# A change to a kernel

A Trainium2 kernel in Tile. Each change is traced through the code before it is run; then its result is given, and at the end why.

## The inputs

The reference program's inputs, by name, type and shape:

~~~text
L0_attn_inputs: float32 [16, 256, 128]
L0_attn_Wq: float32 [128, 32]
L0_attn_Wk: float32 [128, 32]
L0_attn_Wvdown: float32 [128, 32]
L0_attn_Wvup: float32 [32, 128]
L0_ffn_w_gate: int32 [384, 128]
L0_ffn_w_up: int32 [384, 128]
L0_ffn_w_down: int32 [128, 384]
L1_attn_Wq: float32 [4, 128, 128]
L1_attn_Wk: float32 [4, 128, 128]
L1_attn_Wv: float32 [4, 128, 128]
L1_attn_Wo: float32 [4, 128, 128]
L1_attn_bo: float32 [4, 128]
L1_attn_ln1_g: float32 [4, 128]
L1_attn_ln1_b: float32 [4, 128]
L1_attn_W1: float32 [4, 128, 512]
L1_attn_b1: float32 [4, 512]
L1_attn_W2: float32 [4, 512, 128]
L1_attn_b2: float32 [4, 128]
L1_attn_ln2_g: float32 [4, 128]
L1_attn_ln2_b: float32 [4, 128]
L1_ffn_phi: float32 [128, 64, 32]
L1_ffn_W: float32 [64, 128, 128]
L1_ffn_b: float32 [64, 128]
L2_attn_Wq: float32 [128, 128]
L2_attn_Wk: float32 [128, 128]
L2_attn_Wv: float32 [128, 128]
L2_attn_Wo: float32 [128, 128]
L2_ffn_w1: float32 [128, 512]
L2_ffn_b1: float32 [512]
L2_ffn_w2: float32 [512, 128]
L2_ffn_b2: float32 [128]
L3_attn_in_proj_w: float32 [128, 512]
L3_attn_conv_w: float32 [256, 4]
L3_attn_conv_b: float32 [256]
L3_attn_B_proj_w: float32 [128, 1024]
L3_attn_C_proj_w: float32 [128, 1024]
L3_attn_dt_bias: float32 [16]
L3_attn_A_log: float32 [16]
L3_attn_D_param: float32 [16]
L3_attn_out_proj_w: float32 [256, 128]
L3_attn_resid_mix_m: float32 [2, 128]
L3_attn_mamba_scale: float32 [128]
L3_attn_m_fc_w: float32 [128, 512]
L3_attn_m_proj_w: float32 [512, 128]
L3_attn_m_mlp_scale: float32 [128]
L3_attn_resid_mix_a: float32 [2, 128]
L3_attn_q_w: float32 [128, 128]
L3_attn_k_w: float32 [128, 32]
L3_attn_v_w: float32 [128, 32]
L3_attn_o_w: float32 [128, 128]
L3_attn_q_gain: float32 [16]
L3_attn_attn_scale: float32 [128]
L3_attn_a_fc_w: float32 [128, 512]
L3_attn_a_proj_w: float32 [512, 128]
L3_attn_a_mlp_scale: float32 [128]
L3_ffn_gate_w: float32 [128, 8]
L3_ffn_w1: float32 [8, 128, 512]
L3_ffn_w2: float32 [8, 512, 128]
~~~

## The kernel

This version passes the check below. Parts that the changes do not touch are left out, as marked.

~~~python
import math
from contextlib import ExitStack, contextmanager
import numpy as np
import concourse.bass as bass
import concourse.tile as tile
from concourse import mybir
from concourse._compat import with_exitstack
F32 = mybir.dt.float32
I32 = mybir.dt.int32
BF16 = mybir.dt.bfloat16
AF = mybir.ActivationFunctionType
ALU = mybir.AluOpType
AX = mybir.AxisListType
PSUM = bass.MemoryType.PSUM
NB, SEQ, P, D = 16, 256, 128, 128
NG, NT, GT = 8, 4, 512
BANKS = {"mm": 2, "s": 2, "o": 2, "t": 2}
MAMBA_BANKS = {"s": 6, "o": 2, "mm": "s", "t": "s"}
LAST_BANKS = {"s": 5, "sum": 2, "xin": 1, "mm": "s", "t": "s"}
ONE_RING = {"s": 8, "mm": "s", "t": "s"}
RING_BANKS = {"s": 7, "o": 1, "mm": "s", "t": "s"}
NEG = -(2.0**100)
SCAN_HEADS = [8 * c + 2 * j + u for c in range(2) for u in range(2) for j in range(4)]
LN_EPS = 1e-5
RMS_EPS = float(np.finfo(np.float32).eps)
class Pack:
    def __init__(self):
        self.parts, self.at, self.n = [], {}, 0
    def add(self, name, a):
        a = np.asarray(a)
        a = a.reshape(a.shape[0], -1)
        self.at[name] = (self.n, a.shape[1])
        self.n += a.shape[1]
        self.parts.append(a)
    def array(self):
        return np.ascontiguousarray(np.concatenate(self.parts, axis=1))
def rows_to_partitions(w):
    w = np.asarray(w)
    return w.reshape(-1, P, w.shape[1]).transpose(1, 0, 2)
def heads_padded(w):
    out = np.zeros((D, 4, 32), w.dtype)
    out[:, :, :16] = w.reshape(D, 4, 16)
    return out.reshape(D, 128)
def constants():
# ... lines 45 to 52 left out
    c.add("iota", np.tile((p % 64).astype(f), (P, 1)))
# ... lines 54 to 62 left out
    for name, fn in (("cos", np.cos), ("sin", np.sin)):
        c.add(name, np.tile(fn(ang).astype(f).reshape(2, P, 4).transpose(1, 0, 2), (1, 2, 1)))
    return c
def attention_constants():
    p = np.arange(P) % 32
    c = Pack()
    c.add("sel", ((p[:, None] < 12) & (p[:, None] % 4 == np.arange(4)[None, :])).astype(np.float32))
    c.add("rows", np.tile((p[:, None] < 12).astype(np.float32), (1, P)))
    return c
# ... lines 72 to 141 left out
def idle(n):
    for _ in range(n):
        yield
def bc(ap, axis, n):
    ap = ap.unsqueeze(axis)
    shape = list(ap.shape)
    shape[axis] = n
    return ap.to_broadcast(shape)
class Ctx:
    def __init__(self, tc, const, work, psum):
        self.tc, self.nc = tc, tc.nc
        self.c, self.work, self.psum = const, work, psum
        self.turn = 0
        self.banks = {}
        self.cb = {}
    def t(self, shape, tag, bufs=None, pool=None, dt=F32):
        return (pool or self.work).tile(list(shape), dt, tag=tag, name=tag, bufs=bufs)
    def ps(self, tag):
        if isinstance(self.banks[tag], str):
            tag = self.banks[tag]
        return self.psum.tile([P, 512], F32, tag=tag, name="ps_" + tag, bufs=self.banks[tag])
    def interleave(self, steps, depth, lead, order=1):
        steps, active = list(steps), []
        leads = [lead] * len(steps) if isinstance(lead, int) else list(lead)
        while steps or active:
            if steps and len(active) < depth and (not active or active[-1][1] >= active[-1][2]):
                active.append([steps.pop(0), 0, leads.pop(0)])
            for a in active[::order]:
                a[1] += 1
                if next(a[0], self) is self:
                    active.remove(a)
    def copy(self, out, in_):
        self.turn += 1
        if self.turn % 2:
            self.nc.vector.tensor_copy(out, in_)
        else:
            self.nc.scalar.copy(out, in_)
    def rsqrt(self, out, in_, scale, eps):
        n = int(np.prod(in_.shape[1:]))
        g = self.nc.gpsimd
        g.tensor_scalar(out, in_, scale, eps, ALU.mult, ALU.add)
        g.tensor_tensor(out, out, self.mhalf[:, :n], ALU.pow)
    def stats(self, src, kept=""):
        v = self.nc.vector
        bufs = 1 if kept else 6
        st = self.t([P, NT, 6], "ln_st", 3)
        mv = self.t([P, NT, 2], "ln_mv" + kept, bufs)
        for k in range(NT):
            v.bn_stats(out=st[:, k, :], in_=src[:, k, :])
        for k in range(NT):
            v.bn_aggr(out=mv[:, k, :], in_=st[:, k, :])
        rs = self.t([P, NT], "ln_rs" + kept, bufs)
        self.rsqrt(rs, mv[:, :, 1], 1.0, LN_EPS)
        return mv, rs
    def normed(self, out, src, mv, rs):
        for k in range(NT):
            self.nc.vector.tensor_scalar(
                out[:, k, :], src[:, k, :], mv[:, k, 0:1], rs[:, k : k + 1], ALU.subtract, ALU.mult
            )
    def stats_nb(self, src, kept=None):
        mv, rs = self.stats(src)
        g = self.nc.gpsimd
        nb, to = kept or (self.t([P, NT], "ln_nb", 6), rs)
        g.tensor_scalar(nb, mv[:, :, 0], -1.0, None, ALU.mult)
        g.tensor_tensor(nb, nb, rs, ALU.mult)
        if kept:
            g.tensor_copy(to, rs)
        return nb, to
    def normed_act(self, out, src, nb, rs):
        for t in range(NT):
            self.nc.scalar.activation(
                out[:, t, :], src[:, t, :], AF.Identity, bias=nb[:, t : t + 1], scale=rs[:, t : t + 1]
            )
    def norm_to(self, out, src, wait=1):
        mv, rs = self.stats(src)
        for _ in range(wait):
            yield
        self.normed(out, src, mv, rs)
    def norm(self, src, tag, bufs=2, wait=1):
        out = self.t([P, NT, D], tag, bufs)
        yield from self.norm_to(out, src, wait)
        return out
    def residual(self, x, y, wait=1):
        n = yield from self.norm(y, "ln_y", 2, wait)
        self.nc.gpsimd.tensor_tensor(x, x, n, ALU.add)
    def rmsnorm(self, src, tag, bufs=2, wait=0):
# ... lines 228 to 232 left out
        rs = self.t([P, NT], "rms_rs", 3)
# ... lines 234 to 239 left out
    def transposed_ps(self, src, cols=slice(0, D)):
        out = self.ps("t")
        n = cols.stop - cols.start
        for k in range(NT):
            self.nc.tensor.transpose(out[:n, k * P : (k + 1) * P], src[:, k, cols], self.c["ident"])
        return out
    def transposed(self, src, tag, bufs=2, cols=slice(0, D)):
        n = cols.stop - cols.start
        ps = self.transposed_ps(src, cols)
        out = self.t([n, GT], tag, bufs)
        self.copy(out, ps[:n, :])
        return out
    def mm(self, out, lhsT, rhs, start=True, stop=True):
        self.nc.tensor.matmul(out, lhsT=lhsT, rhs=rhs, start=start, stop=stop, skip_group_check=True)
    def tokens_ps(self, xT, w):
        out = self.ps("mm").rearrange("p (t d) -> p t d", t=NT)
        xs = [xT] if len(xT.shape) == 2 else [xT[:, k, :] for k in range(xT.shape[1])]
        ws = [w] if len(w.shape) == 2 else [w[:, k, :] for k in range(w.shape[1])]
        for k in range(NT):
            for j, (a, b) in enumerate(zip(xs, ws, strict=True)):
                self.mm(out[:, k, :], a[:, k * P : (k + 1) * P], b, j == 0, j == len(xs) - 1)
        return out
    def tokens(self, xT, w, tag, bufs=2):
        ps = self.tokens_ps(xT, w)
        out = self.t([P, NT, D], tag, bufs)
        self.copy(out, ps)
        return out
    def attention_pools(self):
# ... lines 268 to 279 left out
        with self.tc.tile_pool(name="att", bufs=1) as pool:
# ... lines 281 to 284 left out
    def variants(self, src, tag):
        nc, mask = self.nc, self.c["head8"]
        out = self.t([P, 4, GT], tag, 2)
        for v in (0, 1):
            nc.scalar.activation(out[:, v, :], src, AF.Copy, scale=mask[:, v : v + 1])
        nc.gpsimd.tensor_tensor(out[:, 2:4, :], bc(src, 1, 2), bc(mask[:, 2:4], 2, GT), ALU.mult)
        return out
    def values_put(self, g, v, src):
        to = self.vm[g % 2][:, :, v, :].rearrange("p t (r n) -> p t r n", r=4)
        lo = 16 * (v % 2)
        self.nc.scalar.copy(to[:, :, :, lo : lo + 8], src)
    def turns(self, items):
        now = 0
        items = [[start, 0, steps] for start, steps in items]
        while items:
            for item in items[:]:
                for _ in range(min(3, now - item[0] + 1 - item[1])):
                    item[1] += 1
                    if next(item[2], self) is self:
                        items.remove(item)
                        break
            now += 1
    def attention_stage(self, head, early, first, tail, beside=iter(())):
        got = [{} for _ in range(NG)]
        heads = [head(g, got[g]) for g in range(NG)]
        for _ in range(first):
            next(heads[0])
        self.attention_pools()
        for _ in heads[0]:
            pass
        def batch(g, b):
            yield from self.attention(g, b, got[g])
            if b == 1:
                yield from tail(g, got[g]["yT"])
        items = [(12 * g + 6 * b, batch(g, b)) for g in range(NG) for b in range(2)]
        items = items[::-1] + [(12 * g - early, heads[g]) for g in range(1, NG)] + [(9, beside)]
        with self.tc.manual_schedule():
            self.turns(items)
# ... lines 323 to 417 left out
    def blocks_transposed(self, e, n, tag):
        tp = self.ps("t")
        for j in range(n):
            self.nc.tensor.transpose(tp[:, j * P : (j + 1) * P], e[:, j * P : (j + 1) * P], self.c["ident"])
        out = self.t([P, 512], tag, 3)
        self.nc.vector.tensor_copy(out[:, : n * P], tp[:, : n * P])
        return out
    def mlp_hidden(self, xT, w1, func, b1=None, bufs=2):
        out = self.t([P, 4, GT], "mlp_h", bufs)
        for f in range(4):
            ps = self.ps("s")
            self.mm(ps, w1[:, f * P : (f + 1) * P], xT)
            bias = 0.0 if b1 is None else b1[:, f : f + 1]
            self.nc.scalar.activation(out[:, f, :], ps, func, bias=bias)
        return out
# ... lines 433 to 456 left out
    def by_feature(src, tag):
        ps = k.transposed_ps(src)
        out = k.t([P, GT], tag, 2)
        nc.scalar.copy(out, ps)
        return out
    def scores(qk, b):
        s = k.ps("s")
        k.mm(s, ident, negs, True, False)
        for t in range(2):
            q = qk[0][:, (2 * b + t) * P : (2 * b + t + 1) * P]
            k.mm(s[:, t * SEQ : (t + 1) * SEQ], q, qk[1][:, b * SEQ : (b + 1) * SEQ], False, t == 1)
        return s
# ... lines 469 to 481 left out
    def weights(sc, nm):
        e = k.t([P, 512], "e", 4)
        sm = k.t([P, 2], "sm", 6)
        for t in range(2):
            sl = slice(t * SEQ, (t + 1) * SEQ)
            nc.scalar.activation(
                e[:, sl], sc[:, sl], AF.Exp, bias=nm[:, t : t + 1], scale=-scale, accum_out=sm[:, t : t + 1]
            )
        return e, sm
    def weights_T(e):
        tp = k.ps("s")
        for j in range(4):
            nc.tensor.transpose(tp[:, j * P : (j + 1) * P], e[:, j * P : (j + 1) * P], k.c["ident"])
        eT = k.t([P, 512], "eT", 3)
        nc.scalar.copy(eT, tp)
        return eT
    def product(eT, val, b):
        ps = k.ps("s")
        for t in range(2):
            for kb in range(2):
                at = (2 * t + kb) * P
                k.mm(ps[:, t * D : (t + 1) * D], eT[:, at : at + P], val[:, 2 * b + kb, :], kb == 0, kb == 1)
        return ps
    def divided(o, ps, sm, b):
        v.reciprocal(sm, sm)
        to = o[:, 2 * b : 2 * b + 2, :]
        v.tensor_tensor(to, ps[:, : 2 * D].rearrange("p (t d) -> p t d", t=2), bc(sm, 2, D), ALU.mult)
    def group(g):
        nb, rs = k.stats_nb(x[g])
# ... lines 511 to 546 left out
        mv, rs = k.stats(o)
# ... lines 548 to 551 left out
        nb, rs = k.stats_nb(x[g])
# ... lines 553 to 583 left out
        mv, rs = k.stats(y)
# ... lines 585 to 588 left out
        nb, rs = k.stats_nb(x[g])
# ... lines 590 to 603 left out
def rest_of_l0(k, x, z, y):
    yield from k.residual(x, y)
    yield
    nb, rs = k.stats_nb(x)
    yield
    k.normed_act(z, x, nb, rs)
# ... lines 610 to 624 left out
    def ffn(i, g):
        late = i == 3 and g in k.over
        yield from l1_ffn(k, z[g], ws[i], rows[f"b2{i}"], xn[g] if late else z[g])
        if i == 3 and not late:
            yield
            yield from k.residual(x[g], z[g])
            yield
            yield from then(g)
# ... lines 633 to 637 left out
    def beside(a, b):
        for _ in a:
            next(b, k)
            yield
    steps[0] = beside(steps[0], rest_of_l0(k, x[NG - 1], z[NG - 1], y7))
    k.interleave(steps, 5, leads, -1)
def l1_norm_T(k, z, g, b):
    xn = yield from k.norm(z, "xn")
    ps = k.transposed_ps(xn)
    out = k.t([P, GT], "xT", 2)
    k.nc.scalar.activation(out, ps, AF.Identity, bias=b, scale=g)
    return out
def l1_ffn(k, z, w, b2, out):
    hT = yield from l1_norm_T(k, z, w["ln2_g"], w["ln2_b"])
    k.nc.gpsimd.tensor_tensor(z, z, bc(b2, 1, NT), ALU.add)
# ... lines 653 to 663 left out
def l1_mix(k, z, w, bo, n, hT=None):
# ... lines 665 to 668 left out
    tiles = lambda b: [slice((2 * b + t) * P, (2 * b + t + 1) * P) for t in range(2)]
# ... lines 670 to 700 left out
    for b in range(2):
# ... lines 702 to 707 left out
        for h, s in enumerate(ss):
            s = s[:, : 3 * P].rearrange("p (j n) -> p j n", j=3)
            k.mm(s[:, 0:3:2, :], ident, bc(negmask, 1, 2), False, True)
            v.tensor_reduce(mx[:, b, :, h, 16], s, AX.X, ALU.max, negate=True)
        v.tensor_tensor(mx[:, b, 1, :, 16], mx[:, b, 1, :, 16], mx[:, b, 2, :, 16], ALU.min)
        if b == 0:
            nc.scalar.activation(q, q, AF.Exp)
            v.scalar_tensor_tensor(ke, ke, 1.0, kr, ALU.min, ALU.add)
        yield
    q2T = k.t([P, GT], "q2T", 2)
# ... lines 718 to 729 left out
    cps = k.ps("mm")[:, : 3 * 65].rearrange("p (u n) -> p u n", u=3)
    first = slice(0, 64)
    for u, t, rows, start, stop in (
        (0, 0, first, True, True), (1, 0, slice(0, P), True, True), (2, 0, slice(0, P), True, False), (2, 1, first, False, True)
    ):
        for b, r in enumerate(halves):
            k.mm(cps[r, u, :], ke[rows, 2 * b + t, :], lin[rows, 2 * b + t, :], start, stop)
    den = k.t([P, 3], "den", 2)
    v.tensor_scalar(den, cps[:, :, 64], 1e-6, None, ALU.add)
    v.reciprocal(den, den)
    at = ctx[:, 1:4, 0:64]
# ... lines 741 to 744 left out
    for b in range(2):
# ... lines 746 to 751 left out
        e = k.t([P, 4, 3, P], "e", 3)
        for h, s in enumerate(ss):
            nc.scalar.activation(e[:, h].rearrange("p j n -> p (j n)"), s[:, : 3 * P], AF.Exp)
        for j in (0, 2):
            nc.gpsimd.affine_select(
                e[:, :, j, :], e[:, :, j, :], [[0, 4], [1, P]], ALU.is_ge, 0.0, base=0, channel_multiplier=-1
            )
        es.append(e)
        yield
    o = k.ps("o")
    for b, e in enumerate(es):
        (_, q1), both = tiles(b), slice(2 * b * P, (2 * b + 2) * P)
        for h, r in enumerate(heads):
            k.mm(o[r, both], val[:, 2 * b, h, :], e[:, h, 0:2, :], b == 0, False)
        for h, r in enumerate(heads):
            k.mm(o[r, q1], val[:, 2 * b + 1, h, :], e[:, h, 2, :], False, b == 1)
    oT = k.t([P, GT], "oT", 1)
# ... lines 769 to 775 left out
    rec = k.t([P, 2, NT, 4], "rec", 2)
    for b, ol in enumerate(ols):
        ts = slice(2 * b, 2 * b + 2)
        v.reciprocal(rec[:, 1, ts], ol[:, :, 64:68])
# ... lines 780 to 800 left out
def soft_inputs(k, x, pool):
    xs = k.dram.tile([P, NG, NT, D], F32, tag="xs", name="xs")
    xn = [pool.tile([P, NT, D], F32, tag=f"mxn{g}", name=f"mxn{g}") for g in range(NG)]
    def fill(g):
        k.nc.sync.dma_start(out=xs[:, g], in_=x[g])
        nb, rs = k.stats_nb(x[g])
        yield
        k.normed_act(xn[g], x[g], nb, rs)
    return xs, xn, fill
def soft_end(k, x, xs, rt, back):
    v, gp = k.nc.vector, k.nc.gpsimd
    k.nc.sync.dma_start(out=back, in_=xs)
    st = k.t([P, NT, 6], "ln_st", 3)
    mv = k.t([P, NT, 2], "ln_mv", 6)
    for t in range(NT):
        v.bn_stats(out=st[:, t, :], in_=x[:, t, :])
    for t in range(NT):
        v.bn_aggr(out=mv[:, t, :], in_=st[:, t, :])
    rs = k.t([P, NT], "ln_rs", 6)
    gp.tensor_tensor(rs, mv[:, :, 1], rt, ALU.mult)
    gp.tensor_tensor(rs, rs, rt, ALU.mult)
    k.rsqrt(rs, rs, 1.0, LN_EPS)
    gp.tensor_tensor(rs, rs, rt, ALU.mult)
    yield from idle(2)
    k.normed(x, x, mv, rs)
    gp.tensor_tensor(x, back, x, ALU.add)
def stage_soft_moe(k, x, w, wdram, bdram, xn, xs, fill):
    nc, v = k.nc, k.nc.vector
    ident = k.c["ident"]
    phi = w["phi"]
# ... lines 831 to 843 left out
    def biases():
        left = k.t([P, 16 * D], "mdisp", 3)
        nc.gpsimd.memset(left, 0.0)
        for i in range(3):
            nc.sync.dma_start(out=left[32 * i : 32 * i + 4, :], in_=bdram)
        nc.gpsimd.tensor_copy(bias, left)
        for i in (1, 2):
            for at in (slice(32, 64), slice(64, P))[i - 1 :]:
                nc.gpsimd.tensor_tensor(left[at, :], left[at, :], bias[at, :], ALU.subtract)
                nc.gpsimd.tensor_copy(bias[at, :], left[at, :])
    def late(g):
        y = k.t([P, NT, D], "slT", 3)
        yield from k.norm_to(y, xn[g])
        nc.gpsimd.tensor_tensor(x[g], x[g], y, ALU.add)
        yield
        yield from fill(g)
    def logits(n):
        lg = lgs[n % 2]
        part = k.t([P, 2, NB], "mpart", 2)
        for b in range(NB):
# ... lines 864 to 869 left out
            nc.scalar.copy(lg[:, :, b, :], ps)
            v.tensor_reduce(part[:, :, b], ps, AX.X, ALU.max)
            yield
        new = k.t([P, 2, NB], "mtop", 4)
        v.tensor_tensor(new, top[-1], part, ALU.max)
        f = fade[n] = k.t([P, 2, NB], "mfade", 3)
        v.tensor_tensor(f, top[-1], new, ALU.subtract)
# ... lines 877 to 880 left out
    def slots(n):
        lg = lgs[n % 2]
        disp, rest = {}, []
        def maxima(c, t):
            src = lg[:, t, :, c * P : (c + 1) * P]
            e = disp[c, t] = k.t([P, NB, P], "mdisp", 3)
            m = k.t([P, P], "mm", 1)
            v.tensor_tensor(e[:, 0:8, :], src[:, 0:8, :], src[:, 8:16, :], ALU.max)
            v.tensor_tensor(e[:, 0:4, :], e[:, 0:4, :], e[:, 4:8, :], ALU.max)
            v.tensor_tensor(e[:, 0:2, :], e[:, 0:2, :], e[:, 2:4, :], ALU.max)
            v.tensor_tensor(m, e[:, 0, :], e[:, 1, :], ALU.max)
            v.tensor_tensor(e, src, bc(m, 1, NB), ALU.subtract)
            nc.scalar.activation(e, e, AF.Exp)
        def weights(c, t):
            e = disp[c, t]
            s = k.t([P, 4, P], "msum", 1)
            v.tensor_tensor(s, e[:, 0:4, :], e[:, 4:8, :], ALU.add)
            for i in (8, 12):
                v.tensor_tensor(s, s, e[:, i : i + 4, :], ALU.add)
            for i in (2, 1):
                v.tensor_tensor(s[:, 0:i, :], s[:, 0:i, :], s[:, i : 2 * i, :], ALU.add)
            r = k.t([P, P], "mrec", 1)
            v.reciprocal(r, s[:, 0, :])
            v.tensor_tensor(e, e, bc(r, 1, NB), ALU.mult)
        def inputs(c, half):
            out = k.t([P, 8, P], "slT", 3)
            for q in range(2):
                ps = k.ps("mm").rearrange("p (b n) -> p b n", b=4)
                for i in range(4):
                    b = 8 * half + 4 * q + i
                    for t in range(2):
                        g, at = tile_of(b, t)
                        k.mm(ps[:, i, :], xn[g][:, at, :], disp[c, t][:, b, :], t == 0, t == 1)
                nc.scalar.copy(out[:, 4 * q : 4 * q + 4, :], ps)
            return out
        def experts(c, half, slT):
            pss = [k.ps("mm") for _ in range(2)]
            at = (2 * n + c) * D
            for ps in pss:
                k.mm(ps, quarter, bc(bias[:, at : at + D], 1, 4), True, False)
            for q, ps in enumerate(pss):
                for i in range(4):
                    for e in range(4):
# ... lines 924 to 971 left out
    def share(n):
        lg = lgs[n % 2]
        got = k.t([P, 2, NB], "mgot", 2)
        f = fade[n]
        for b in range(NB):
# ... lines 977 to 991 left out
            for t in range(2):
                g, at = tile_of(b, t)
                if n:
                    v.scalar_tensor_tensor(x[g][:, at, :], x[g][:, at, :], f[:, t, b : b + 1], ps[:, t, 0:D], ALU.mult, ALU.add)
                else:
                    v.tensor_copy(x[g][:, at, :], ps[:, t, 0:D])
            nc.scalar.copy(got[:, :, b], ps[:, :, D])
# ... lines 999 to 1006 left out
    def end(g, f, got):
# ... lines 1008 to 1010 left out
        v.tensor_tensor(r, r, got[:, :, bs], ALU.add)
        rt = k.over[g] if g in k.over else k.t([P, NT], "mendt", 3)
        v.reciprocal(rt.rearrange("p (b t) -> p t b", b=2), r)
        if g in k.over:
# ... lines 1015 to 1020 left out
    for n in range(-2, blocks):
        parts = [
            share(n) if n >= 0 else None,
            logits(n + 2) if n + 2 < blocks else None,
            slots(n + 1) if 0 <= n + 1 < blocks else None,
        ]
        if n == -2:
# ... lines 1028 to 1031 left out
        while parts:
            done = [p for p in parts[:] if next(p, k) is k]
            parts = [p for p in parts if p not in done]
def stage_l2_attn(k, x, w, xs, decays):
    nc, v = k.nc, k.nc.vector
    def beside():
        for g, rt in k.over.items():
            yield from soft_end(k, x[g], xs[:, g], rt, k.t([P, NT, D], "back", 1))
            yield
        yield from decays
    def head(g, got):
        yield
        if g == 0:
            xn = k.t([P, NT, D], "xn", 1)
            k.normed_act(xn, x[g], *k.kept)
            yield from idle(3)
        else:
            xn = yield from k.norm(x[g], "xn", 1, 2)
            yield
        ps = k.transposed_ps(xn)
        xT = k.t([P, GT], "xT", 2)
        nc.scalar.copy(xT, ps)
        yield from idle(2)
        ps = k.ps("mm")
        k.mm(ps, w["wk"], xT)
        got["kT"] = k.t([P, GT], "kT", 3)
        nc.scalar.copy(got["kT"], ps)
        yield
        ps = k.ps("mm")
        k.mm(ps, w["wq"], xT)
        got["qT"] = k.t([P, GT], "qT", 2)
        v.tensor_scalar(got["qT"], ps, 8.0**-0.5, None, ALU.mult)
        yield
        got["km"] = k.variants(got["kT"], "km")
        yield from idle(6)
        got["qm"] = k.variants(got["qT"], "qm")
        yield from idle(2)
        ps = k.tokens_ps(xT, w["wv"]).rearrange("p t (r v d) -> p t r v d", r=4, v=4)
        for n in range(4):
            k.values_put(g, n, ps[:, :, :, n, :])
        yield
    def tail(g, yT):
        yield
        ps = k.tokens_ps(yT, w["wo"])
        y = k.t([P, NT, D], "y", 2)
        nc.scalar.copy(y, ps)
        yield
        yield from k.residual(x[g], y, 2)
    k.attention_stage(head, 10, 4, tail, beside())
def l2_ffn(k, x, w, b2):
    v = k.nc.vector
    mv, rs = k.stats(x)
    yield
    xn = k.t([P, NT, D], "n", 3)
    k.normed(xn, x, mv, rs)
    yield
    ps = k.transposed_ps(xn)
    xT = k.t([P, GT], "nT", 3)
    k.nc.scalar.copy(xT, ps)
    yield
    h = k.t([P, 4, GT], "mlp_h", 1)
    for n in range(4):
        ps = k.ps("s")
        k.mm(ps, w["w1"][:, n * P : (n + 1) * P], xT)
        k.nc.scalar.activation(h[:, n, :], ps, AF.Gelu, bias=w["b1"][:, n : n + 1])
        if n % 2:
            yield
    ps = k.tokens_ps(h, w["w2"].rearrange("p (c n) -> p c n", c=4))
    yield
    y = k.t([P, NT, D], "y", 2)
    v.tensor_tensor(y, ps, bc(b2, 1, NT), ALU.add)
    yield
    mv, rs = k.stats(y)
    yield from idle(2)
    k.normed(y, y, mv, rs)
    k.nc.gpsimd.tensor_tensor(x, x, y, ALU.add)
    yield
def l3_decays(k, rows, lm, pool):
    nc, v = k.nc, k.nc.vector
    e = k.t([P, 16], "sp_e", 1, pool)
    nc.scalar.activation(e, rows["dt_bias"], AF.Abs)
# ... lines 1113 to 1126 left out
    dt = k.t([P, 16], "dt", 1, pool)
    v.scalar_tensor_tensor(dt, rows["dt_bias"], 0.0, acc, ALU.max, ALU.add)
    a = k.t([P, 16], "sp_a", 1, pool)
    nc.scalar.activation(a, rows["A_log"], AF.Exp)
    v.scalar_tensor_tensor(a, a, -1.0, dt, ALU.mult, ALU.mult)
    yield
    for h in range(16):
        nc.scalar.activation(lm[:, h, :], k.c["diff"], AF.Exp, scale=a[:, h : h + 1])
        yield from idle(3)
        for at in (0, SEQ):
# ... lines 1137 to 1139 left out
        yield
def l3_values(k, g, xm, w, got):
    nc, v = k.nc, k.nc.vector
    xv = k.scan_val[g % 2]
    sq = k.t([P, NT, D], "rms_sq", 2)
    nc.gpsimd.tensor_tensor(sq, xm, xm, ALU.mult)
    yield
    ss = k.t([P, NT], "rms_ss", 3)
    v.tensor_reduce(ss, sq, AX.X, ALU.add)
    rs = k.t([P, NT], "rms_rs", 3)
    k.rsqrt(rs, ss, 1.0 / D, RMS_EPS)
    yield
    n = k.t([P, NT, D], "n", 3)
    v.tensor_tensor(n, xm, bc(rs, 2, D), ALU.mult)
    ps = k.transposed_ps(xm)
    got["xmT"] = k.t([P, GT], "xmT", 2)
    nc.scalar.copy(got["xmT"], ps)
    yield
    ps = k.transposed_ps(n)
    nT = k.t([P, GT], "nT", 3)
    nc.scalar.copy(nT, ps)
    yield
    win = w["in"]
    pads = []
    for c in range(2):
        ps = k.ps("mm")
        k.mm(ps, win[:, c * P : (c + 1) * P], nT)
        pad = k.t([P, 2, SEQ + 3], "pad", 2)
        nc.gpsimd.memset(pad[:, :, 0:3], 0.0)
        nc.scalar.copy(pad[:, :, 3:], ps.rearrange("p (b n) -> p b n", b=2))
        pads.append(pad)
    yield
    val = got["val"] = k.t([P, 2, GT], "val", 2)
    gate = got["gate"] = k.t([P, 2, GT], "gate", 2)
    for c, pad in enumerate(pads):
        tap = lambda j, c=c: w["convw"][:, 4 * c + j : 4 * c + j + 1]
        acc = val[:, c, :]
        acc2 = acc.rearrange("p (b n) -> p b n", b=2)
        v.tensor_scalar(acc2, pad[:, :, 3:], tap(3), w["convb"][:, c : c + 1], ALU.mult, ALU.add)
        for j in range(3):
            v.scalar_tensor_tensor(acc2, pad[:, :, j : j + SEQ], tap(j), acc2, ALU.mult, ALU.add)
        yield
        nc.scalar.activation(acc, acc, AF.Silu)
        ps = k.ps("mm")
        k.mm(ps, win[:, (2 + c) * P : (3 + c) * P], nT)
        nc.scalar.activation(gate[:, c, :], ps, AF.Silu)
        yield
        ps = k.ps("t")
        for t in range(NT):
            nc.tensor.transpose(ps[:, t * P : (t + 1) * P], val[:, c, t * P : (t + 1) * P], k.c["ident"])
        src = ps.rearrange("p (t i u d) -> p t i u d", t=NT, i=4, u=2)
        for u in range(2):
            nc.scalar.copy(xv[:, :, 8 * c + u : 8 * c + 8 : 2, 16 * u : 16 * u + 16], src[:, :, :, u, :])
    yield
def l3_scan(k, g, xm, w, lm, got):
    nc, v = k.nc, k.nc.vector
    xv = k.scan_val[g % 2]
    pairs = []
    def project(j):
        out = []
        for name in "BC":
            ps = k.ps("mm")
            k.mm(ps, w[name][:, j * P : (j + 1) * P], got["xmT"])
            s = k.t([P, GT], name + "T", 4)
            nc.scalar.copy(s, ps)
            out.append(s)
        pairs.append(out)
    for j in range(2):
        project(j)
        yield
    val, gate = got["val"], got["gate"]
    ms, y = [], None
    for t in range(10):
        if t < 8:
            n, new = SEQ * (t % 2), []
            for i in range(2):
                B, C = pairs[2 * (t // 2) + i]
                ss = [k.ps("s") for _ in range(2)]
                for hh, s in enumerate(ss):
                    r = slice(64 * hh, 64 * hh + 64)
                    k.mm(s[:, 0:SEQ], B[r, n : n + P], C[r, n : n + SEQ], True, False)
                for hh, s in enumerate(ss):
                    r = slice(64 * hh, 64 * hh + 64)
                    k.mm(s[:, SEQ : SEQ + P], B[r, n + P : n + SEQ], C[r, n + P : n + SEQ], False, True)
                for hh, s in enumerate(ss):
                    m = k.t([P, SEQ + P], "scan", 10)
                    v.tensor_tensor(m, s[:, : SEQ + P], lm[:, SCAN_HEADS[4 * (t // 2) + 2 * i + hh], :], ALU.mult)
                    new.append(m)
        if t in (5, 9):
            yc = val[:, t // 8, :]
            v.scalar_tensor_tensor(yc, yc, w["D"][:, t // 8 : t // 8 + 1], y, ALU.mult, ALU.add)
            nc.gpsimd.tensor_tensor(yc, yc, gate[:, t // 8, :], ALU.mult)
        if 0 < t < 9:
            if t in (1, 5):
                y = k.ps("o")
            last, n = t - 1, SEQ * ((t - 1) % 2)
            for kb in range(2):
                to = slice(n + kb * P, n + SEQ)
                for j, m in enumerate(ms):
                    k.mm(
                        y[32 * j : 32 * j + 32, to],
                        xv[:, 2 * (last % 2) + kb, SCAN_HEADS[4 * (last // 2) + j], :],
                        m[:, kb * SEQ : (kb + 2) * P],
                        last % 4 == 0 and kb == 0,
                        last % 4 == 3 and kb == 1,
                    )
        if t < 6:
            project(t + 2)
        ms = new
        yield
    ps = k.tokens_ps(val, w["out"].rearrange("p (c n) -> p c n", c=2))
    yield
    v.tensor_tensor(xm, ps, xm, ALU.add)
    yield
def scaled(k, w, row):
    w = w.rearrange("p (c n) -> p c n", n=D)
    k.nc.vector.tensor_tensor(w, w, bc(row, 1, w.shape[1]), ALU.mult)
def l3_mid_mlp(k, x, fc, proj):
    nc, v = k.nc, k.nc.vector
    sq = k.t([P, NT, D], "rms_sq", 2)
    nc.gpsimd.tensor_tensor(sq, x, x, ALU.mult)
    yield
    ss = k.t([P, NT], "rms_ss", 3)
    v.tensor_reduce(ss, sq, AX.X, ALU.add)
    rs = k.t([P, NT], "rms_rs", 3)
    k.rsqrt(rs, ss, 1.0 / D, RMS_EPS)
    yield from idle(2)
    n = k.t([P, NT, D], "n", 3)
    v.tensor_tensor(n, x, bc(rs, 2, D), ALU.mult)
    yield
    ps = k.transposed_ps(n)
    nT = k.t([P, GT], "nT", 3)
    nc.scalar.copy(nT, ps)
    yield
    h = k.t([P, 4, GT], "mlp_h", 1)
    for i in range(4):
        ps = k.ps("s")
        k.mm(ps, fc[:, i * P : (i + 1) * P], nT)
        nc.scalar.activation(h[:, i, :], ps, AF.Relu)
        nc.scalar.activation(h[:, i, :], h[:, i, :], AF.Square)
        if i % 2:
            yield
    ps = k.tokens_ps(h, proj.rearrange("p (c n) -> p c n", c=4))
    yield
    v.tensor_tensor(x, ps, x, ALU.add)
    yield
def l3_rotated(k, xa, w, bufs=1, pool=None):
    nc, v = k.nc, k.nc.vector
    sq = k.t([P, NT, D], "rms_sq", min(bufs, 2))
    nc.gpsimd.tensor_tensor(sq, xa, xa, ALU.mult)
    yield from idle(3)
    ss = k.t([P, NT], "rms_ss", 3)
    v.tensor_reduce(ss, sq, AX.X, ALU.add)
    rs = k.t([P, NT], "rms_rs", 3)
    k.rsqrt(rs, ss, 1.0 / D, RMS_EPS)
    yield from idle(2)
    n = k.t([P, NT, D], "n", bufs)
    v.tensor_tensor(n, xa, bc(rs, 2, D), ALU.mult)
    yield
    ps = k.transposed_ps(n)
    nT = k.t([P, GT], "nT", bufs)
    nc.scalar.copy(nT, ps)
    yield from idle(2)
    qkv = k.t([P, NT, 288], *(("gate", 2) if pool else ("qkv", 1)))
    for t in range(NT):
        ps = k.ps("mm")
        k.mm(ps[:, :288], nT[:, t * P : (t + 1) * P], w["qkv"])
        nc.scalar.copy(qkv[:, t, :], ps[:, :288])
        if t % 2:
            yield
    qk = qkv[:, :, 0:256].rearrange("p t (h d) -> p t h d", d=8)
    sq = k.t([P, NT, 256], *(("val", 2) if pool else ("sq", 1)))
    tmp = sq.rearrange("p t (h d) -> p t h d", d=8)
    nc.gpsimd.tensor_tensor(tmp, qk, qk, ALU.mult)
    vs = k.t([P, NT, 32], "vs", 1 if pool else 2, pool)
    nc.gpsimd.tensor_copy(vs, qkv[:, :, 256:288])
    yield from idle(3)
    ss = k.t([P, NT * 32], "ss", 2)
    v.tensor_reduce(ss, sq.rearrange("p t (h d) -> p (t h) d", d=8), AX.X, ALU.add)
    v.tensor_scalar(ss, ss, 1.0 / 8, RMS_EPS, ALU.mult, ALU.add)
    yield
    nc.scalar.activation(ss, ss, AF.Sqrt)
    yield
    v.reciprocal(ss, ss)
    yield from idle(2)
    v.tensor_tensor(qk, qk, bc(ss.rearrange("p (t h) -> p t h", t=NT), 3, 8), ALU.mult)
    yield
    x1, x2 = qk[:, :, :, 0:4], qk[:, :, :, 4:8]
    trig = {n: bc(k.c[n].rearrange("p (t d) -> p t d", t=NT), 2, 32) for n in ("cos", "sin")}
    rot = k.t([P, NT, 256], "rot", 1, pool)
    r4 = rot.rearrange("p t (h d) -> p t h d", d=8)
    nc.gpsimd.tensor_tensor(r4[:, :, :, 0:4], x1, trig["cos"], ALU.mult)
    nc.gpsimd.tensor_tensor(r4[:, :, :, 4:8], x2, trig["cos"], ALU.mult)
    yield
    v.tensor_tensor(tmp[:, :, :, 0:4], x2, trig["sin"], ALU.mult)
    v.tensor_tensor(tmp[:, :, :, 4:8], x1, trig["sin"], ALU.mult)
    yield from idle(2)
    v.tensor_tensor(r4[:, :, :, 0:4], r4[:, :, :, 0:4], tmp[:, :, :, 0:4], ALU.add)
    v.tensor_tensor(r4[:, :, :, 4:8], r4[:, :, :, 4:8], tmp[:, :, :, 4:8], ALU.subtract)
    return rot, vs
def l3_gqa(k, xa, w, gain, first):
    nc, v = k.nc, k.nc.vector
    def head(g, got):
        if g == 0:
            yield
            rot, vs = first
        else:
            rot, vs = yield from l3_rotated(k, xa[g], w)
        yield
        ps = k.transposed_ps(rot, slice(P, 2 * P))
        got["kT"] = k.t([P, GT], "kT", 3)
        nc.scalar.copy(got["kT"], ps)
        yield
        got["qT"] = k.t([P, GT], "qT", 2)
        v.tensor_scalar(got["qT"], k.transposed_ps(rot, slice(0, P)), gain, 1.0 / math.sqrt(8.0), ALU.mult, ALU.mult)
        yield
        got["km"] = k.variants(got["kT"], "km")
        yield from idle(6)
        for t in range(NT):
            src = vs[:, t, :].rearrange("p (r d) -> p r d", r=4)
            to = k.vm[g % 2][:, t].rearrange("p v (r n) -> p v r n", r=4)
            for u in range(2):
                nc.scalar.copy(to[:, u::2, :, 16 * u : 16 * u + 8], bc(src, 1, 2))
        yield from idle(2)
        got["qm"] = k.variants(got["qT"], "qm")
        yield
    def tail(g, yT):
        yield
        ps = k.tokens_ps(yT, w["o"])
        y = k.t([P, NT, D], "y", 2)
        nc.scalar.copy(y, ps)
        yield
        nc.gpsimd.tensor_tensor(xa[g], xa[g], y, ALU.add)
        yield
    k.attention_stage(head, 26, 1, tail)
def stage_trunk(k, x, l2, b2, w, rows, lm, xm, first, pool):
    nc, v = k.nc, k.nc.vector
    mix_m, mix_a = rows["resid_mix_m"], rows["resid_mix_a"]
    msum = k.t([P, D], "msum", 1)
    k.scan_val = [k.t([P, NT, 16, 32], f"scan_val{i}", 1) for i in range(2)]
    got = [{} for _ in range(NG)]
    def before(g):
        yield from l2_ffn(k, x[g], l2, b2)
        if g == 0:
            nc.gpsimd.tensor_tensor(msum, mix_m[:, 0:D], mix_m[:, D : 2 * D], ALU.add)
        got[g]["norm"] = k.stats(x[g], f"_{g}")
        yield from idle(3)
        n0 = k.t([P, NT, D], "y", 2)
        k.normed(n0, x[g], *got[g]["norm"])
        nc.gpsimd.tensor_tensor(xm[g], n0, bc(msum, 1, NT), ALU.mult)
        if g < 2:
            nc.gpsimd.memset(k.scan_val[g], 0.0)
        if g == 0:
            scaled(k, w["out"], rows["mamba_scale"])
            scaled(k, w["mproj"], rows["m_mlp_scale"])
            scaled(k, w["o"], rows["attn_scale"])
            scaled(k, w["aproj"], rows["a_mlp_scale"])
        yield
        yield from l3_values(k, g, xm[g], w, got[g])
    def behind(g):
        yield from l3_mid_mlp(k, xm[g], w["mfc"], w["mproj"])
        n0 = k.t([P, NT, D], "y", 2)
        k.normed(n0, x[g], *got[g]["norm"])
        nc.gpsimd.tensor_tensor(n0, n0, bc(mix_a[:, D : 2 * D], 1, NT), ALU.mult)
        yield from idle(2)
        v.tensor_tensor(xm[g], xm[g], bc(mix_a[:, 0:D], 1, NT), ALU.mult)
        nc.gpsimd.tensor_tensor(xm[g], xm[g], n0, ALU.add)
        yield
    def rotate():
        first.extend((yield from l3_rotated(k, xm[0], w, 3, pool)))
    at = [23 + 8 * g for g in range(NG)]
    items = [(at[g] - 2, l3_scan(k, g, xm[g], w, lm, got[g])) for g in range(NG)]
    items += [(at[g] + 12, behind(g)) for g in range(NG)]
    items += [(at[g] - 23, before(g)) for g in range(NG)][::-1]
    with k.tc.manual_schedule():
        k.turns(items + [(at[-1] - 5, rotate())])
def stage_last(k, x, xm, w, xn, probs, out):
    nc, v = k.nc, k.nc.vector
    ident, ones = k.c["ident"], k.c["ones"]
    ne, cap, nb = 8, 64, 4
    iota = k.c["iota"].rearrange("p (e c) -> p e c", e=2)
    slots, sums = {}, {}
    def normed(out, src, mv, rs):
        nb = k.t([P, NT], "ln_nb", 3)
        nc.gpsimd.tensor_scalar(nb, mv[:, :, 0], -1.0, None, ALU.mult)
        nc.gpsimd.tensor_tensor(nb, nb, rs, ALU.mult)
        yield from idle(2)
        for t in range(NT):
            nc.scalar.activation(
                out[:, t, :], src[:, t, :], AF.Identity, bias=nb[:, t : t + 1], scale=rs[:, t : t + 1]
            )
    def last(g):
        xg = xm[g]
        sq = k.t([P, NT, D], "rms_sq", 2)
        nc.gpsimd.tensor_tensor(sq, xg, xg, ALU.mult)
        yield
        ss = k.t([P, NT], "rms_ss", 3)
        v.tensor_reduce(ss, sq, AX.X, ALU.add)
        rs = k.t([P, NT], "rms_rs", 3)
        k.rsqrt(rs, ss, 1.0 / D, RMS_EPS)
        yield from idle(2)
# ... lines 1441 to 1459 left out
        v.tensor_tensor(y, y, xg, ALU.add)
        mv, rs = k.stats(y)
        yield from idle(2)
        k.normed(y, y, mv, rs)
        nc.gpsimd.tensor_tensor(x[g], x[g], y, ALU.add)
        yield
        mv, rs = k.stats(x[g])
        yield from normed(xn[g], x[g], mv, rs)
        yield
        ps = k.transposed_ps(xn[g])
# ... lines 1470 to 1478 left out
        m = k.t([P, NT], "pm", 3)
        v.tensor_reduce(m, p, AX.X, ALU.max)
        v.tensor_tensor(p, p, bc(m, 2, ne), ALU.subtract)
        nc.scalar.activation(p, p, AF.Exp)
# ... lines 1483 to 1489 left out
    def selection(q):
# ... lines 1491 to 1497 left out
        for n in range(cap // 8):
            best = k.t([rows, 8], "best", 2)
            v.max(out=best, in_=cur)
            nxt = k.t([rows, SEQ], "top", 2)
            v.match_replace(out=nxt, in_to_replace=best, in_values=cur, imm_value=-1.0)
# ... lines 1503 to 1514 left out
        rank = k.ps("s")[:, : 2 * rows].rearrange("p (t r) -> p t r", t=2)
        k.mm(rank[:, 0, :], k.c["before"], mk[:, 0, :])
        k.mm(rank[:, 1, :], ones, mk[:, 0, :], True, False)
        k.mm(rank[:, 1, :], k.c["before"], mk[:, 1, :], False, True)
        slot = slots[q] = k.t([P, 2, rows], "slot", 3)
        v.scalar_tensor_tensor(slot, rank, 1.0, mk, ALU.add, ALU.mult)
        v.tensor_scalar(slot, slot, -1.0, None, ALU.add)
        yield
    def pair_of(q, pair):
        def one_hot(i):
            b, r = nb * q + i, i * ne + 2 * pair
            hot = k.t([P, 2, P], "hot", 6)
            by_expert = hot.rearrange("p t (e c) -> p t e c", e=2)
            v.tensor_tensor(by_expert, bc(iota, 1, 2), bc(slots[q][:, :, r : r + 2], 3, cap), ALU.is_equal)
            back = k.t([P, 2, P], "back", 6)
            at = b * ne + 2 * pair
            nc.gpsimd.tensor_tensor(
                back.rearrange("p t (e c) -> p t e c", e=2), by_expert, bc(probs[:, :, at : at + 2], 3, cap), ALU.mult
            )
            return hot, back
# ... lines 1535 to 1577 left out
        if pair == 0:
            sums[q] = [k.ps("sum").rearrange("p (t d) -> p t d", t=NT) for _ in range(2)]
        for u, o in enumerate(sums[q]):
            for n in range(NT):
                i, t = 2 * u + n // 2, n % 2
# ... lines 1583 to 1589 left out
        yield
        got = [k.stats(ob) for ob in obs]
        yield from idle(2)
        for u, ob in enumerate(obs):
            g = 2 * q + u
            n = k.t([P, NT, D], "ln_y", 3)
            k.normed(n, ob, *got[u])
            nc.gpsimd.tensor_tensor(x[g], x[g], n, ALU.add)
            nc.sync.dma_start(out=out[2 * g : 2 * g + 2].rearrange("b (t p) d -> p (b t) d", p=P), in_=x[g])
        yield
    items = []
    for q in range(4):
        items += [(25 + 8 * q + 2 * pair, pair_of(q, pair)) for pair in range(4)]
    items = items[::-1] + [((19, 25, 33, 42)[q], selection(q)) for q in range(4)]
    items += [((0, 1, 3, 5, 7, 9, 19, 21)[g], last(g)) for g in range(NG)]
    with k.tc.manual_schedule():
        k.turns(items)
@with_exitstack
def program(ctx: ExitStack, tc: tile.TileContext, xin, dram, at, out):
    nc = tc.nc
    pool = lambda name, side="left", **kw: tc.tile_pool(name=name, bufs=1, side=side, **kw)
    weights = {}
    def opened(name, side):
        weights[name] = pool(name, side)
        return weights[name].__enter__()
    def closed(name):
        weights[name].__exit__(None, None, None)
    def load(p, name, only=None, dt=F32):
        got = {}
        for n, (a, width) in at[name].items():
            if only is not None and n not in only:
                continue
            src = dram[name][:, a : a + width]
            t = p.tile([src.shape[0], width], dt, tag=f"{name}_{n}", name=f"{name}_{n}")
            nc.sync.dma_start(out=t, in_=src)
            got[n] = t
        return got
    def load_rows(p, name):
        n = dram[name].shape[1]
        t = p.tile([P, n], F32, tag=name, name=name)
        nc.sync.dma_start(out=t, in_=dram[name].to_broadcast([P, n]))
        return {x: t[:, a : a + w] for x, (a, w) in at[name].items()}
    base = ctx.enter_context(pool("base"))
    p0 = opened("w0", "right")
    x = [base.tile([P, NT, D], F32, tag=f"x{g}", name=f"x{g}") for g in range(NG)]
    for g in range(NG):
        nc.sync.dma_start(out=x[g], in_=xin[2 * g : 2 * g + 2].rearrange("b (t p) d -> p (b t) d", p=P))
        if g == 0:
            const = load(base, "const", {"ident"})
            l0, l0v = load(p0, "l0"), load(p0, "l0v")
            const.update(load(base, "const", {"negmask"}))
        elif g == 2:
            l0f = load(p0, "l0f", dt=I32)
    const.update(load(base, "const", set(at["const"]) - {"ident", "negmask"}))
    k = Ctx(tc, const, None, None)
    k.load = load
    k.mhalf = base.tile([P, P], F32, tag="mhalf", name="mhalf")
    nc.gpsimd.memset(k.mhalf, -0.5)
    k.over = {g: base.tile([P, NT], F32, tag=f"over{g}", name=f"over{g}") for g in (NG - 2, NG - 1)}
    k.kept = [base.tile([P, NT], F32, tag=f"kept{n}", name=f"kept{n}") for n in range(2)]
    rows1 = load_rows(base, "l1rows")
    @contextmanager
    def phase(name, banks=BANKS, side="left"):
        with pool("work_" + name, side) as k.work, tc.tile_pool(name="psum_" + name, bufs=1, space=PSUM) as k.psum:
            k.banks = banks
            yield
    def stage(name, side, fn, *args, banks=BANKS):
        with phase(name, banks, side):
            fn(k, x, *args)
    pa = opened("wa", "left")
    l1 = [load(pa, f"l1_{i}") for i in range(4)]
    k.dram = ctx.enter_context(tc.tile_pool(name="spill", bufs=1, space=bass.MemoryType.DRAM))
    pz = opened("z", "left")
    z = [pz.tile([P, NT, D], F32, tag=f"z{g}", name=f"z{g}") for g in range(NG)]
    hand = [pz.tile(shape, F32, tag=f"hand_{n}", name=f"hand_{n}") for n, shape in (("y", [P, NT, D]), ("xT", [P, GT]))]
    stage("l0", "left", stage_l0, l0, l0v, l0f, z, l1[0], *hand, banks=ONE_RING)
    closed("w0")
    l2 = load(opened("wb", "right"), "l2")
    psoft = opened("soft", "right")
    l1f = load(psoft, "l1f")
    xs, xn, fill = soft_inputs(k, x, psoft)
    stage("l1a", "left", stage_l1_attn, l1, rows1, z, fill, xn, *hand, banks=RING_BANKS)
    closed("z")
    closed("wa")
    stage("l1f", "left", stage_soft_moe, l1f, dram["l1fw"], dram["l1fb"], xn, xs, fill)
    closed("soft")
    pe = opened("we", "right")
    last = load(pe, "l3", {"afc", "aproj"})
    pc = opened("wc", "right")
    l3 = load(pc, "l3", set(at["l3"]) - set(last))
    l3.update(last)
    rows3 = load_rows(pc, "l3rows")
    pl = opened("lm", "right")
    lm = pl.tile([P, 16, SEQ + P], F32, tag="lm", name="lm")
    stage("l2a", "left", stage_l2_attn, l2, xs, l3_decays(k, rows3, lm, pl), banks=RING_BANKS)
    pm = opened("xm", "left")
    xm = [pm.tile([P, NT, D], F32, tag=f"xm_{g}", name=f"xm_{g}") for g in range(NG)]
    with pool("first", "left") as pf:
        first = []
        stage("l3m", "left", stage_trunk, l2, rows1["l2b2"], l3, rows3, lm, xm, first, pf, banks=MAMBA_BANKS)
        closed("lm")
        with phase("l3g", RING_BANKS):
            l3_gqa(k, xm, l3, l3["gain"], first)
    closed("wc")
    pd = opened("wd", "right")
    last.update(load(pd, "moe"))
    en = [pd.tile([P, NT, D], F32, tag=f"exn{g}", name=f"exn{g}") for g in range(NG)]
    probs = pd.tile([P, 2, NB * 8], F32, tag="probs", name="probs")
    stage("last", "left", stage_last, xm, last, en, probs, out, banks=LAST_BANKS)
    closed("wd")
    closed("we")
    closed("wb")
    closed("xm")
def kernel(**inputs):
    import concourse.bacc as bacc
    from concourse.bass_utils import run_bass_kernel_spmd
    inputs = {n: np.asarray(a) for n, a in inputs.items()}
    packed = packs(inputs)
    nc = bacc.Bacc("TRN2", target_bir_lowering=False, num_devices=1)
    arrays = {"in_x": np.ascontiguousarray(inputs["L0_attn_inputs"])}
    arrays.update({f"in_{n}": p.array() for n, p in packed.items()})
    aps = {
        n: nc.dram_tensor(n, a.shape, mybir.dt.from_np(a.dtype), kind="ExternalInput").ap() for n, a in arrays.items()
    }
    out = nc.dram_tensor("out_0", (NB, SEQ, D), F32, kind="ExternalOutput").ap()
    with tile.TileContext(nc) as tc:
        program(
            tc, aps["in_x"], {n: aps[f"in_{n}"] for n in packed}, {n: p.at for n, p in packed.items()}, out
        )
    r = run_bass_kernel_spmd(nc, [arrays], core_ids=[0])
    return r.results[0]["out_0"]
~~~

## The check

Each version is built for the chip and then run in the instruction-level simulator with its race detector on. The run must end, and the outputs must be finite and agree with the reference within bounds. A version can fail by a data race, a semaphore race, a deadlock, NaN or inf, wrong values, a read of memory that it has not written, or a refusal by the build. The simulator fills memory that was never written with NaN and refuses most reads of bytes that still belong to an earlier tile. Tile gives a tile its slot at its first write; tiles of one tag take their slots in the order in which the code first writes them, while other ready work may be reordered; a deadlock over slots is found when the kernel is built.

## Change 1, to the kernel above

~~~diff
--- before.py
+++ after.py
@@ -1077,11 +1077,18 @@
         nc.scalar.copy(y, ps)
         yield
         yield from k.residual(x[g], y, 2)
+        if g == 0:
+            yield from idle(2)
+            mv, rs = k.stats(x[g])
+            yield from idle(2)
+            nc.scalar.copy(k.kept2[0], mv)
+            nc.scalar.copy(k.kept2[1], rs)
     k.attention_stage(head, 10, 4, tail, beside())
-def l2_ffn(k, x, w, b2):
+def l2_ffn(k, x, w, b2, got=None):
     v = k.nc.vector
-    mv, rs = k.stats(x)
-    yield
+    mv, rs = got or k.stats(x)
+    if not got:
+        yield
     xn = k.t([P, NT, D], "n", 3)
     k.normed(xn, x, mv, rs)
     yield
@@ -1337,7 +1344,7 @@
     v.tensor_tensor(r4[:, :, :, 0:4], r4[:, :, :, 0:4], tmp[:, :, :, 0:4], ALU.add)
     v.tensor_tensor(r4[:, :, :, 4:8], r4[:, :, :, 4:8], tmp[:, :, :, 4:8], ALU.subtract)
     return rot, vs
-def l3_gqa(k, xa, w, gain, first):
+def l3_gqa(k, x, xa, w, gain, mix, first):
     nc, v = k.nc, k.nc.vector
     def head(g, got):
         if g == 0:
@@ -1371,7 +1378,16 @@
         yield
         nc.gpsimd.tensor_tensor(xa[g], xa[g], y, ALU.add)
         yield
-    k.attention_stage(head, 26, 1, tail)
+    k.attention_stage(head, 26, 5, tail, next_mix(k, x[NG - 1], xa[NG - 1], mix, k.kept2))
+def next_mix(k, x, xm, mix, norm):
+    nc = k.nc
+    n0 = k.t([P, NT, D], "y", 2)
+    k.normed(n0, x, *norm)
+    nc.gpsimd.tensor_tensor(n0, n0, bc(mix[:, D : 2 * D], 1, NT), ALU.mult)
+    yield from idle(2)
+    nc.vector.tensor_tensor(xm, xm, bc(mix[:, 0:D], 1, NT), ALU.mult)
+    nc.gpsimd.tensor_tensor(xm, xm, n0, ALU.add)
+    yield
 def stage_trunk(k, x, l2, b2, w, rows, lm, xm, first, pool):
     nc, v = k.nc, k.nc.vector
     mix_m, mix_a = rows["resid_mix_m"], rows["resid_mix_a"]
@@ -1379,7 +1395,8 @@
     k.scan_val = [k.t([P, NT, 16, 32], f"scan_val{i}", 1) for i in range(2)]
     got = [{} for _ in range(NG)]
     def before(g):
-        yield from l2_ffn(k, x[g], l2, b2)
+        yield from l2_ffn(k, x[g], l2, b2, k.kept2 if g == 0 else None)
+        yield from idle(at[g] - 23 - early[g])
         if g == 0:
             nc.gpsimd.tensor_tensor(msum, mix_m[:, 0:D], mix_m[:, D : 2 * D], ALU.add)
         got[g]["norm"] = k.stats(x[g], f"_{g}")
@@ -1398,19 +1415,18 @@
         yield from l3_values(k, g, xm[g], w, got[g])
     def behind(g):
         yield from l3_mid_mlp(k, xm[g], w["mfc"], w["mproj"])
-        n0 = k.t([P, NT, D], "y", 2)
-        k.normed(n0, x[g], *got[g]["norm"])
-        nc.gpsimd.tensor_tensor(n0, n0, bc(mix_a[:, D : 2 * D], 1, NT), ALU.mult)
-        yield from idle(2)
-        v.tensor_tensor(xm[g], xm[g], bc(mix_a[:, 0:D], 1, NT), ALU.mult)
-        nc.gpsimd.tensor_tensor(xm[g], xm[g], n0, ALU.add)
-        yield
+        if g == NG - 1:
+            nc.vector.tensor_copy(k.kept2[0], got[g]["norm"][0])
+            nc.vector.tensor_copy(k.kept2[1], got[g]["norm"][1])
+        else:
+            yield from next_mix(k, x[g], xm[g], mix_a, got[g]["norm"])
     def rotate():
         first.extend((yield from l3_rotated(k, xm[0], w, 3, pool)))
     at = [23 + 8 * g for g in range(NG)]
+    early = [min(4 * g, 12) + 8 * max(g - 3, 0) for g in range(NG)]
     items = [(at[g] - 2, l3_scan(k, g, xm[g], w, lm, got[g])) for g in range(NG)]
-    items += [(at[g] + 12, behind(g)) for g in range(NG)]
-    items += [(at[g] - 23, before(g)) for g in range(NG)][::-1]
+    items += [(at[g] + 12, behind(g)) for g in range(NG)][::-1]
+    items += [(early[g], before(g)) for g in range(NG)][::-1]
     with k.tc.manual_schedule():
         k.turns(items + [(at[-1] - 5, rotate())])
 def stage_last(k, x, xm, w, xn, probs, out):
@@ -1646,6 +1662,7 @@
     k.mhalf = base.tile([P, P], F32, tag="mhalf", name="mhalf")
     nc.gpsimd.memset(k.mhalf, -0.5)
     k.over = {g: base.tile([P, NT], F32, tag=f"over{g}", name=f"over{g}") for g in (NG - 2, NG - 1)}
+    k.kept2 = [base.tile(shape, F32, tag=f"kept2{n}", name=f"kept2{n}") for n, shape in enumerate(([P, NT, 2], [P, NT]))]
     k.kept = [base.tile([P, NT], F32, tag=f"kept{n}", name=f"kept{n}") for n in range(2)]
     rows1 = load_rows(base, "l1rows")
     @contextmanager
@@ -1689,7 +1706,7 @@
         stage("l3m", "left", stage_trunk, l2, rows1["l2b2"], l3, rows3, lm, xm, first, pf, banks=MAMBA_BANKS)
         closed("lm")
         with phase("l3g", RING_BANKS):
-            l3_gqa(k, xm, l3, l3["gain"], first)
+            l3_gqa(k, x, xm, l3, l3["gain"], rows3["resid_mix_a"], first)
     closed("wc")
     pd = opened("wd", "right")
     last.update(load(pd, "moe"))
~~~

### Trace

1. Hunks, in order.
- `stage_l2_attn.tail`: for g = 0, two idle turns, `k.stats(x[0])` (tags ln_st, ln_mv, ln_rs), two more, then two ScalarE copies into `k.kept2`.
- `l2_ffn`: new argument `got`; when given, no stats and no first yield.
- `l3_gqa`: new arguments; `first` goes 1 to 5; `next_mix` on group 7 runs as `beside` (tag y, `x[7]`, `xm[7]`, `kept2`).
- `before`: passes `kept2` for g = 0; an idle of `at[g] - 23 - early[g]` follows `l2_ffn`.
- `behind`: group 7 stores its statistics in `kept2`; the others call `next_mix`. The list of `behind` items is reversed.
- `early`: new start turns for `before`, moving the use of n, nT, mlp_h, y and PSUM tag s.
- `program`: two base tiles, [P,4,2] and [P,4]; the call passes `x` and `rows3["resid_mix_a"]`.

2. Is `kept2` written before it is read? In the tail, `k.residual(x[g], y, 2)` ends with the GpSimd add to `x[0]`, and `k.stats(x[g])` follows it in code. The shapes [P,4,2] and [P,4] equal those of `mv` and `rs`. The two `nc.scalar.copy` calls read and write SBUF, which ScalarE may do. In l2a `soft_end` changes only groups 6 and 7, so `x[0]` stays fixed until the trunk. `mv, rs = got or k.stats(x)` unpacks a two-element list. This closes: both names are filled in l2a and first read in l3m.

3. Second use of `kept2`: `nc.vector.tensor_copy(k.kept2[0], got[g]["norm"][0])` for g = 7 comes at about turn 100, long after `before(0)` read it. Tile tracks the write after read. In l3g, `next_mix` reads what those copies wrote.

4. Is `xm[7]` finished before its head in l3g? `beside` starts at turn 9: normed and multiply at 9, an empty step at 10, the two final updates at 11. `head(7)` starts at 12*7 - 26 = 58. `rows3` lies in pool wc, closed only after l3g. Closed by `closed("wc")` standing after the phase.

5. Does `first = 5` touch `k.vm` too early? Head 0's steps are: first yield; `rot, vs = first` and yield; kT; qT; then `variants` and the first idle yield. That is five, and `k.vm` is first named after `idle(6)`. The mask is `self.c["head8"]`; the printed `attention_constants` adds only sel and rows. The lines of `constants` that would add head8 are partly left out, as is `attention_pools`. The printed order raises no fault.

6. Numbers for `early`: 0, 4, 8, 12, 20, 28, 36, 44. Against `at[g] - 23` = 0, 8, 16, ..., 56 the idles are 0, 4, 8, 12, 12, 12, 12, 12, none negative. Generators run only inside `turns`, after `early` is bound. After the idle, `before` resumes on its former turn, g = 0 one turn sooner.

7. Steps of `l2_ffn` for g >= 1: 0 stats, 1 normed, 2 transpose, 3 hidden n = 0,1, 4 hidden n = 2,3, 5 `tokens_ps(h, ...)`, 6 y, 7 stats, 8 empty, 9 residual. The mlp_h tile lives in steps 3 to 5. `k.t([P, 4, GT], "mlp_h", 1)` has one slot, shared with `l3_mid_mlp`.
`l3_mid_mlp` steps: 0 sq, 1 reduce, 2 empty, 3 n, 4 transpose, 5 hidden i = 0,1, 6 hidden i = 2,3, 7 tokens. `behind(g)` starts at 35 + 8g, so its mlp_h lives in turns 40+8g to 42+8g: 40-42, 48-50, ..., 96-98.

8. Do the two uses meet on the one slot? Before the change, `l2_ffn` held it in turns 8g+3 to 8g+5: 35-37, 43-45, 51-53, 59-61. None of these meets 40-42, 48-50 or 56-58. After the change: g = 0 gives 2-4, g = 1 7-9, g = 4 23-25, g = 5 31-33, g = 6 39-41, g = 7 47-49. Group 6 meets `behind(0)` in turns 40 and 41; group 7 meets `behind(1)` in 48 and 49.

9. Turn 40 by hand. At turn 39 `before(6)` first-writes h in blocks 0 and 1 and takes the only slot. At turn 40 `turns` walks the items: scans, then `behind`, then `before`. So `behind(0)` issues `nc.scalar.activation(h[:, i, :], ps, AF.Relu)` on a new mlp_h first. That write needs the slot of `before(6)`, free only after its blocks 2 and 3 are written and `tokens_ps(h, ...)` has read all four. Blocks 2 and 3 are ScalarE Gelu instructions, later in the same turn; the matmuls come at turn 41. The Trainium skill's page on PSUM says ScalarE's queue is strict FIFO. With the ScalarE queue in code order, the Relu waits for Gelus standing behind it: a cycle.

10. Can reordering break that cycle? Outside hand ordering, other ready work may be moved, and the Gelus could go first, since at most a few of the six s banks are held. These items run under `with k.tc.manual_schedule():`, whose name and the hand-placed idles point to code order per engine. Its exact rule is not printed, so this stays the one uncertainty.

11. Other tags under the new phase. y (2 slots): `before(6)` 42-45, `behind(0)` 44-46, `before(4)`'s n0 at 45 after `before(6)` releases in the same turn (reversed order): peak 2. nT (3): l3_values g2 33-38, `before(6)` 38-40, `behind(0)` 39-41, l3_values g3 from 41: at most 3. s: the `tokens_ps` results of scan 1 and `before(6)` are both held from 41 to 42, leaving four banks. These close by count; only mlp_h does not.

12. Weighing: data flow through `kept2`, `xm[7]` and `x[0]` holds, so wrong values or unwritten reads are not indicated. Space growth is tiny. The fault met first is the single mlp_h slot at turn 40, certain if manual order is code order. The forecast is a deadlock over that slot, found when the kernel is built; the remaining chance lies in the scheduler letting the Gelus pass the Relu.

Verdict before the run: it deadlocks (chance of passing: 33 in 100).

### Result

The version deadlocked.

~~~text
DeadlockException: Deadlock detected!
Tile mlp_h_21874 (needed by I-21877, InstActivation from kernel.py::1285) is waiting for a slot of tag 'mlp_h' (without tag= or offset=, a tile's tag is its name) of pool 'work_l3m' (bufs=1); all of that tag's slots are held by mlp_h_21816.
Tile ps_s_21907 (needed by I-21909, InstMatmult from kernel.py::253) is waiting for a slot of tag 's' of pool 'psum_l3m' (bufs=6); all of that tag's slots are held by ps_s_21875, ps_s_21879, ps_s_21883, ps_s_21886, ps_s_21891, ps_s_21898.
If the tiles on a line above must be live at the same time, raise bufs= for their tag or give some of them another tag.
  line 1732, in kernel: with tile.TileContext(nc) as tc:
~~~

## Trying a fix

Steps 8 and 9 found this fault: the activation I-21877 is the Relu of `behind(0)`, mlp_h_21874 its hidden tile, and mlp_h_21816 the tile of `before(6)` in the single slot. The six full banks of tag s, with ps_s_21907 waiting, follow from that stop.

~~~diff
--- before.py
+++ after.py
@@ -1424,5 +1424,5 @@
         first.extend((yield from l3_rotated(k, xm[0], w, 3, pool)))
     at = [23 + 8 * g for g in range(NG)]
-    early = [min(4 * g, 12) + 8 * max(g - 3, 0) for g in range(NG)]
+    early = [4 * g if g < 4 else 8 * (g - 1) for g in range(NG)]
     items = [(at[g] - 2, l3_scan(k, g, xm[g], w, lm, got[g])) for g in range(NG)]
     items += [(at[g] + 12, behind(g)) for g in range(NG)][::-1]
~~~

Groups 4 to 7 start at 24, 32, 40 and 48, still eight turns early. Their mlp_h turns become 27-29, 35-37, 43-45 and 51-53, clear of 40-42, 48-50 and 56-58. This restores the passing kernel's phase against scans and `behind`, so y, nT and s should fit as before. The remaining risk is a hidden fault in l3g from `first` = 5 or `next_mix`; passing is likely. Chance of passing: 84 in 100.

The patched version passed the check.

The run confirms that the build now completes and the check passes; the patched version was not run on a chip. The patch cures the fault for the check, and groups 4 to 7 give up four turns of the change's head start. Groups 4 and 5 did not meet `behind` on mlp_h by step 8's count, so moving them was not shown to be needed; no run tested it alone.

## Why change 1 failed

The deciding rule, from the code and the message: with one slot under `manual_schedule`, a write that waits for the slot must not be issued, on the same engine, ahead of work that the holder still needs before its release. Before the change, spacing protected these lines: `l2_ffn` held the slot in 35-37 and 43-45, on either side of 40-42, so waiter and holder never shared a turn.

On a chip. The build stops while the instructions are being ordered, so no program exists and nothing reaches a chip.

The trace in hindsight. Steps 7 to 9 decided it, and they hold; they name the tag and the Relu that the message reports, and the turn, which the message does not give.

Step 10 left open whether the Gelus could pass the Relu under `manual_schedule`, whose rule is not printed. The result settles that they did not. The second meeting in step 8, group 7 with `behind(1)`, was not reached in the failing run; the patched version lacks it too. Step 5 rested on left-out lines for `head8`; the patched version keeps `first = 5`, so its pass closes that doubt for the check. The `kept2` and `next_mix` reasoning of steps 2 to 4 is likewise unchanged in the patched version.

To carry over. When start turns of hand-ordered generators move, list the turns from first write to last read for each tag that the generators share. Where all of a tag's slots, here only one, are held at once, check whether the waiting write is issued ahead of work on the same engine that a holder still needs before its release.
